# A change to a kernel

A Trainium2 kernel in raw Bass. Each change is traced through the code before it is run; then its result is given, and at the end why.

## The inputs

From the reference program:

~~~python
kernel_name = 'mk_hybrid_d1_jaxref_r4_891d67'
~~~

The reference program's inputs, by name, type and shape:

~~~text
L0_attn_a_x: float32 [8, 512, 256]
L0_attn_a_w_qkv: float32 [256, 3072]
L0_attn_a_w_out: float32 [1024, 256]
L0_attn_a_b_out: float32 [256]
L0_attn_b_w_aq: float32 [256, 8, 128]
L0_attn_b_w_ak: float32 [256, 8, 128]
L0_attn_b_w_av: float32 [256, 8, 128]
L0_attn_b_w_ao: float32 [8, 128, 256]
L0_ffn_norm_w: float32 [256]
L0_ffn_gate_w: float32 [8, 256]
L0_ffn_gate_b: float32 [8]
L0_ffn_mlp1_w: float32 [8, 512, 256]
L0_ffn_mlp1_b: float32 [8, 512]
L0_ffn_mlp2_w: float32 [8, 256, 256]
L0_ffn_mlp2_b: float32 [8, 256]
~~~

## The kernel

This version passes the check below. Parts that the changes do not touch are left out, as marked.

~~~python
from contextlib import ExitStack
import numpy as np
import concourse.bass as bass
from concourse import mybir
F32 = mybir.dt.float32
F32R = mybir.dt.float32r
I32 = mybir.dt.int32
U32 = mybir.dt.uint32
ALU = mybir.AluOpType
ACT = mybir.ActivationFunctionType
AX = mybir.AxisListType.X
NB, N, D = 8, 512, 256
TT = N // 128
NT = NB * TT
NU = NB * 8
# ... lines 16 to 36 left out
def program(nc, T):
    ctx = ExitStack()
    def sem(name):
        return ctx.enter_context(nc.semaphore(name))
    def dram(name, shape):
        return nc.dram_tensor(name, shape, F32).ap()
    with ctx:
# ... lines 44 to 85 left out
        on = sb("on", [128, NSP], F32R)
# ... lines 87 to 104 left out
        d_cst, v_mh, d_gw = sem("d_cst"), sem("v_mh"), sem("d_gw")
        d_wo = sem("d_wo")
        d_w1s, p_w1, d_w1o, d_w, d_w2 = (sem(n) for n in ("d_w1s", "p_w1", "d_w1o", "d_w", "d_w2"))
        r_ms, r_rk, r_op, r_sl, r_c = (sem(n) for n in ("r_ms", "r_rk", "r_op", "r_sl", "r_c"))
        d_sc, d_z, r_cn, r_tab, r_et, r_sel = (sem(n) for n in ("d_sc", "d_z", "r_cn", "r_tab", "r_et", "r_sel"))
        d_id, r_val, r_st, r_ls = (sem(n) for n in ("d_id", "r_val", "r_st", "r_ls"))
        d_g, f_x = [sem(f"d_g{i}") for i in range(4)], sem("f_x")
        a_whi, v_wlo = sem("a_whi"), sem("v_wlo")
        d_st = [sem(f"d_st{i}") for i in range(8)]
        d_b0, a_bh, v_bl, d_b1 = sem("d_b0"), sem("a_bh"), sem("v_bl"), sem("d_b1")
        class Phase:
            def __init__(self, s, nx):
                self.m_x, self.m_qk, self.m_v, self.m_s = (sem(n + s) for n in ("m_x", "m_qk", "m_v", "m_s"))
                self.m_t, self.m_o, self.m_y = (sem(n + s) for n in ("m_t", "m_o", "m_y"))
                self.m_h, self.m_lg = sem("m_h" + s), sem("m_lg" + s)
                self.a_xT, self.a_q, self.a_exp, self.a_pt = (sem(n + s) for n in ("a_xT", "a_q", "a_exp", "a_pt"))
                self.a_o = sem("a_o" + s)
                self.n_p = sem("n_p" + s)
                self.a_h, self.a_hT, self.a_ev = (sem(n + s) for n in ("a_h", "a_hT", "a_ev"))
                self.v_xT, self.v_mx, self.v_rc = (sem(n + s) for n in ("v_xT", "v_mx", "v_rc"))
                self.v_x1 = sem("v_x1" + s)
                self.v_st = [sem("v_st0" + s), sem("v_st1" + s)]
                self.v_xn, self.v_xl, self.v_lg = (sem(n + s) for n in ("v_xn", "v_xl", "v_lg"))
                self.v_top, self.v_w = sem("v_top" + s), sem("v_w" + s)
                self.p_rs = [sem("p_rs0" + s), sem("p_rs1" + s)]
                self.p_r2, self.p_xs = sem("p_r2" + s), sem("p_xs" + s)
                self.d_x = [sem(f"d_x{i}{s}") for i in range(nx)]
                self.d_h, self.d_r = sem("d_h" + s), sem("d_r" + s)
# ... lines 133 to 182 left out
        def route(e, q, ph, bt, piece):
# ... lines 184 to 202 left out
            else:
                e.wait_ge(r_op, 2 * s + 2)
                if s:
                    e.wait_ge(d_sc, 128 * s)
                e.tensor_copy(dI[:], dF[:]).then_inc(r_sl, 1)
        def put_ids(e, ph, bt, n):
            s = NB * ph + bt
            t, j = divmod(n, 2)
# ... lines 211 to 217 left out
            e.indirect_dma_start(slotD[ph], bass.IndirectOffsetOnAxis(ap=dI[:, t, j:j + 1], axis=0), cst[:, col:col + 1],
                                 None).then_inc(d_sc, 16)
        Gs = []
        def gather(e, ph, q, a):
            if a == 0:
                e.wait_ge(r_ls, 4 * ph + 2)
                e.wait_ge(q.d_h, 16 * K1)
                e.wait_ge(q.p_xs, NB - 2)
# ... lines 226 to 233 left out
        def fetch_ids(e, ph, k):
            e.wait_ge(d_sc, 128 * (NB * ph + (K1, NB)[k]))
# ... lines 236 to 309 left out
            elif piece == 15:
                e.wait_ge(r_tab, b + 13)
                e.tensor_tensor(dt[:], dt[:], tk[:, 0:E], ALU.subtract).then_inc(r_tab, 1)
        def pick(e, ph, k):
            n = (L1, L2)[k]
            e.wait_ge(r_sel, 2 * ph + k + 1)
            e.wait_ge(d_id, 16 * (2 * ph + k + 1))
            for h in range(2):
                i = e.matmul(bank[7][:, 64:64 + n], idT[:, h], Sel[:, h, 0:n], start=h == 0, stop=h == 1)
            i.then_inc(r_val, 1)
        def places(e, ph, k, piece):
            n, off, b = (L1, L2)[k], (0, L1)[k], 4 * (2 * ph + k)
            v, w = ls[:, 0, 0:n], ls[:, 1, 0:n]
            if piece == 0:
                e.wait_ge(r_val, 2 * ph + k + 1)
                e.tensor_copy(v, bank[7][:, 64:64 + n]).then_inc(r_st, 1)
            elif piece == 1:
                e.wait_ge(r_st, b + 1)
                e.tensor_scalar(pl[:, 0, 0:n], v, float(NT * 128), float(NT * 128), ALU.is_gt, ALU.mult).then_inc(r_st, 1)
            elif piece == 2:
                e.scalar_tensor_tensor(pl[:, 1, 0:n], v, 0.0, cst[:, C_PAD + off:C_PAD + off + n], ALU.is_equal,
                                       ALU.mult).then_inc(r_st, 1)
            elif piece == 3:
                e.tensor_scalar(w, v, -1.0, 0.0, ALU.add, ALU.max).then_inc(r_st, 1)
            elif piece == 4:
                e.wait_ge(r_st, b + 4)
                e.tensor_tensor(idx[:, off:off + n], w, pl[:, 0, 0:n], ALU.subtract).then_inc(r_ls, 1)
            else:
                e.scalar_tensor_tensor(place[:, off:off + n], v, -1.0, pl[:, 1, 0:n], ALU.add, ALU.add).then_inc(r_ls, 1)
        def attention_a():
            c = ExitStack()
# ... lines 341 to 347 stand in the diff
                Wh = b("Wh", [128, 2, 3072], F32R)
                Wl = b("Wl", [128, 2, 3072], F32R)
                reach(PB + 64 * 1024, "gap_0", c)
                W1h = W1A[:].rearrange("p x k n -> p x (k n)")
                xTh = b("xTh", [128, 2, 2, 512], F32R)
                xTl = b("xTl", [128, 2, 2, 512], F32R)
                QS, KS = (b(f"q{i}", [128, 2, 2, 512], F32R) for i in range(2))
                KL = b("q2", [128, 2, 2, 512], F32R)
                V = b("V", [128, 2, TT, 512])
                P = b("P", [128, 3, WIDE])
                PT = b("PT", [128, 2, WIDE])
                OT = b("OT", [128, 8, 512])
                tab = b("tab", [128, 512])
                q.spare = nc.sbuf_base + 2 * TT * D * 4
                X = b("X", [128, 3, TT, D])
                xn = b("xn", [128, TT, D])
                mn, rs, rc = (b(n, [128, 3, 4]) for n in ("mn", "rs", "rc"))
                sts, mvs, ves, rstds, hh, ss, r2, lg, v8, i8, if8, dv = gate_buffers(b)
                hT = stage
                def turned(bt, kc):
                    return 2 * bt + kc + 1
                def score(h, t):
                    o = bank[2 + (3 * h + min(3 - t, 2)) % 2]
                    return o[:, 256:384] if t == 0 else o[:, 0:(t + 1) * 128]
                def v_bank(g, t):
                    if g == 0:
                        return t % 2
                    return 1 if g % 2 and t == 3 else 7
                def flip(h, part):
                    return 3 * h + part
                def halves(u, j):
                    return 4 * u + 2 * j + 2
                def tensor(e):
# ... lines 381 to 393 left out
                    def proj_qk(u, j):
                        bt, p = divmod(u, 8)
# ... lines 396 to 401 left out
                        if j and u > 5 and u % 8 == 6:
                            e.wait_ge(v_v, u + 2)
                        elif u == 0:
                            e.wait_ge(v_v, 3 + j)
                        else:
                            e.wait_ge(v_q, halves(u - 1, j))
# ... lines 408 to 414 left out
                    def proj_v(g, t):
                        bt, half = divmod(g, 2)
# ... lines 417 to 422 left out
                        if g == 0 and t > 1:
                            e.wait_ge(v_v, t - 1)
                        elif g and v_bank(g, t) == 1:
                            e.wait_ge(v_q, halves(4 * g + 1, 1))
                        elif g and t:
                            e.wait_ge(v_v, 4 * g + t)
                        elif g % 2:
                            if bt + 1 < NB:
                                e.wait_ge(q.v_xT, turned(bt + 1, 1))
                            else:
                                e.wait_ge(r_tab, 1)
                        elif g > 2:
                            e.wait_ge(r_op, 2 * bt - 3)
                        elif g:
                            e.wait_ge(v_v, 4 * g - 1)
                        o, ts = bank[v_bank(g, t)][:], slice(t * 128, (t + 1) * 128)
                        for kc in range(2):
                            h, l = Wh[:, kc, c0:c0 + 512], Wl[:, kc, c0:c0 + 512]
                            e.matmul(o, xTh[:, bt % 2, kc, ts], h, start=kc == 0, stop=False)
                            e.matmul(o, xTh[:, bt % 2, kc, ts], l, start=False, stop=False)
                            i = e.matmul(o, xTl[:, bt % 2, kc, ts], h, start=False, stop=kc == 1)
                        i.then_inc(q.m_v, 1)
                    def scores(h, t):
                        u, hl = divmod(h, 2)
                        k = u % 2
                        w = (t + 1) * 128
                        ts = slice(t * 128, w)
                        o = score(h, t)
                        if h == 0 and t == 3:
                            e.wait_ge(v_kz, 2)
# ... lines 453 to 459 stand in the diff
                            e.wait_ge(q.v_mx, 4 * h)
                        elif t == 1:
                            e.wait_ge(q.v_mx, 4 * h + 1)
                        e.matmul(o, QS[:, k, hl, ts], KS[:, k, hl, 0:w], start=True, stop=False)
                        i = e.matmul(o, QS[:, k, hl, ts], KL[:, k, hl, 0:w], start=False, stop=True)
                        if t != 1:
                            i.then_inc(q.m_s, 1)
                    def turn_p(h, part):
                        n = flip(h, part)
                        o = bank[4 + n % 2]
                        if part == 0:
                            e.wait_ge(q.n_p, h + 1)
                        if n > 1:
                            e.wait_ge(q.a_pt, n - 1)
                        at = 0
                        for cc in PARTS[part]:
                            for t in range(cc, TT):
                                i = e.transpose(o[:, at:at + 128],
                                                P[:, h % 3, OFF[t] + cc * 128:OFF[t] + cc * 128 + 128], ident)
                                at += 128
                        i.then_inc(q.m_t, 1)
                    def attend(u):
                        g = u // 4
                        e.wait_ge(q.a_pt, 6 * u + 6)
                        if u % 4 == 0:
                            e.wait_ge(v_v, 4 * g + 4)
                        if u:
                            e.wait_ge(q.a_o, u)
                        for cc in range(TT):
                            w = 512 - cc * 128
# ... lines 490 to 494 left out
                    def outproj(bt, half):
                        if half:
                            e.wait_ge(q.v_x1, 2 * bt + 1)
                        else:
# ... lines 499 to 504 left out
                            else:
                                e.wait_ge(v_v, 8 * bt + 12)
# ... lines 507 to 515 left out
                    def gate_turn(bt, kc):
                        e.wait_ge(q.a_h, bt + 1)
                        if kc == 0:
                            e.wait_ge(q.v_x1, 2 * bt + 2)
                            e.wait_ge(q.v_xT, turned(min(bt + 2, NB - 1), 1))
                            if bt < NB - 1:
                                e.wait_ge(v_v, 8 * bt + 15)
# ... lines 523 to 547 left out
                    for u in range(NU):
                        bt, p = divmod(u, 8)
                        nx = bt + 1 < NB
                        for hl in range(2):
                            h = 2 * u + hl
                            if h + 2 < 2 * NU:
# ... lines 554 to 563 left out
                            if u + 2 + hl < NU:
# ... lines 565 to 578 left out
                                e.wait_ge(q.v_lg, bt)
                                if bt == NB - 1:
                                    e.wait_ge(r_st, 1)
                                rank(e, 0, bt - 1)
                            if p == 3 and bt and hl:
                                if bt == NB - 1:
                                    e.wait_ge(r_tab, 1)
                                gate_turn(bt - 1, 0)
                            if p == 4 and bt and hl == 0:
                                gate_turn(bt - 1, 1)
                        if p == 4 and bt:
                            gate_logits(bt - 1)
                        attend(u)
                    return outproj, gate_turn, gate_logits
                def scalar(e):
                    def split(n):
                        cn, kc = SPLIT[n]
                        cs = slice(cn * 512, (cn + 1) * 512)
                        if cn < 2:
                            e.wait_ge(p_qs, (0, 1, 6, 7).index(n) + 1)
                        else:
                            e.wait_ge(d_st[n % 8], 16 * (n // 8) + 16)
                        e.copy(Wh[:, kc, cs], OT[:, n % 8]).then_inc(a_whi, 1)
                    def x_high(bt, kc):
                        e.wait_ge(q.m_x, turned(bt, kc))
                        if bt > 1 and kc == 0:
                            e.wait_ge(q.m_qk, 16 * bt - 16)
                            e.wait_ge(q.m_v, 8 * bt - 8)
                        e.copy(xTh[:, bt % 2, kc], bank[7][:]).then_inc(q.a_xT, 1)
                    def high(u, j):
                        e.wait_ge(q.m_qk, 2 * u + j + 1)
# ... lines 610 to 616 stand in the diff
                    def exps(h):
                        pb = h % 3
                        e.wait_ge(q.v_mx, 4 * h + 4)
                        if h > 2:
                            e.wait_ge(q.v_rc, h - 2)
                        for t in range(TT):
                            ps = P[:, pb, OFF[t]:OFF[t] + (t + 1) * 128]
                            i = e.activation(ps, ps, ACT.Exp, bias=mn[:, pb, t:t + 1], scale=-1.0,
                                             accum_out=rs[:, pb, t:t + 1])
                        i.then_inc(q.a_exp, 1)
                    def copy_p(h, part):
                        n = flip(h, part)
                        cs = PARTS[part]
                        w = sum((TT - cc) * 128 for cc in cs)
                        e.wait_ge(q.m_t, n + 1)
                        if h > 1 and part == 0:
                            e.wait_ge(q.m_o, h // 2)
                        e.copy(PT[:, h % 2, PTO[cs[0]]:PTO[cs[0]] + w], bank[4 + n % 2][:, 0:w]).then_inc(q.a_pt, 1)
                    def heads(u):
                        e.wait_ge(q.m_o, u + 1)
                        if u == 0:
                            e.wait_ge(v_wlo, 12)
                        if u > 7:
                            e.wait_ge(q.m_y, 2 * (u // 8))
                        e.copy(OT[:, u % 8], bank[6][:]).then_inc(q.a_o, 1)
                    def gate_in(bt):
                        e.wait_ge(q.v_xl, 4 * bt + 4)
                        e.wait_ge(q.p_r2, 5 * bt + 5)
                        if bt:
                            e.wait_ge(q.d_h, 16 * bt)
                            e.wait_ge(q.m_h, 2 * bt)
# ... lines 648 to 676 left out
                    for u in range(NU):
                        bt, p = divmod(u, 8)
                        nx = bt + 1 < NB
                        for hl in range(2):
# ... lines 681 to 688 left out
                            if h + 2 < 2 * NU:
                                exps(h + 2)
                            if u + 2 + hl < NU:
# ... lines 692 to 700 left out
                def vector(e):
                    def split(n):
                        cn, kc = SPLIT[n]
                        cs = slice(cn * 512, (cn + 1) * 512)
# ... lines 705 to 708 left out
                        if t == 0 and w == 0:
                            e.wait_ge(q.d_x[bt % 3], 16 * (bt // 3) + 16)
                        elif t == 0:
                            e.wait_ge(q.v_x1, 2 * bt + 2)
                        e.bn_stats(sts[:, w, t], X[:, bt % 3, t]).then_inc(q.v_st[w], 1)
                    def gather_stats(w, bt):
                        e.wait_ge(q.v_st[w], 5 * bt + 4)
                        for t in range(TT):
                            i = e.bn_aggr(mvs[:, w, t], sts[:, w, t])
                        i.then_inc(q.v_st[w], 1)
                    def normal(w, bt, t):
                        if t == 0:
                            e.wait_ge(q.p_rs[w], 2 * bt + 2)
                            if w == 0 and bt > 2:
                                e.wait_ge(q.d_r, 16 * bt - 32)
                            elif w:
                                e.wait_ge(q.m_x, turned(min(bt + 1, NB - 1), 1))
                                if bt > NB - 3:
                                    e.wait_ge(q.d_r, 16 * bt)
                        e.tensor_scalar(xn[:, t], X[:, bt % 3, t], mvs[:, w, t, 0:1], rstds[:, w, t:t + 1],
                                        ALU.subtract, ALU.mult).then_inc((q.v_xn, q.v_xl)[w], 1)
                    def x_low(bt, kc):
                        e.wait_ge(q.a_xT, turned(bt, kc))
                        e.tensor_tensor(xTl[:, bt % 2, kc], bank[7][:], xTh[:, bt % 2, kc].bitcast(F32),
                                        ALU.subtract).then_inc(q.v_xT, 1)
                    def low(u, j):
                        k = u % 2
                        for hl in range(2):
                            own, other = (slice(64 * i, 64 * i + 64) for i in (hl, 1 - hl))
                            H = (QS, KS)[j][own, k, hl]
# ... lines 739 to 744 stand in the diff
                            e.wait_ge(q.m_o, 4 * g - 4)
                        e.tensor_copy(V[:, g % 2, t], bank[v_bank(g, t)][:]).then_inc(v_v, 1)
                    def maxima(h, t):
                        pb, w = h % 3, (t + 1) * 128
                        e.wait_ge(q.m_s, 3 * h + min(4 - t, 3))
                        if h > 2 and t == 3:
                            e.wait_ge(q.m_t, flip(h - 3, 3))
                        if h == 0 and t == 3:
                            e.wait_ge(d_tab, 16)
                        e.tensor_tensor_reduce(out=P[:, pb, OFF[t]:OFF[t] + w], in0=score(h, t),
                                               in1=tab[:, 512 - w:512], scale=-SLOPES[h % 16], scalar=3e38, op0=ALU.add,
                                               op1=ALU.min, accum_out=mn[:, pb, t:t + 1]).then_inc(q.v_mx, 1)
                    def invert(h):
                        e.wait_ge(q.a_exp, h + 1)
                        if h > 2:
                            e.wait_ge(q.n_p, h - 2)
                        e.reciprocal(rc[:, h % 3], rs[:, h % 3]).then_inc(q.v_rc, 1)
                    def residual(bt, half):
                        k = bt % 3
                        e.wait_ge(q.m_y, 2 * bt + half + 1)
                        e.wait_ge(p_xb, 4 * bt + 4)
                        xh = X[:, k, 2 * half:2 * half + 2]
                        e.tensor_tensor(xh, bank[7][:].rearrange("p (t d) -> p t d", t=2), xh,
                                        ALU.add).then_inc(q.v_x1, 1)
                    AT_LIST = (15, 16, 17, 22, 23, 24, 25, 26, 27, 28, 33, 34, 35, 36, 37, 38)
                    def gate_norm():
                        e.wait_ge(d_gw, 48)
                        e.tensor_tensor(gw[:], gw[:], nw[:].rearrange("p (k a) -> p k a", a=1).broadcast_to([128, 2, E]),
                                        ALU.mult).then_inc(v_gw, 1)
                    def norm_w1(i):
# ... lines 775 to 777 left out
                    def between(u, s):
                        bt, p = divmod(u, 8)
# ... lines 780 to 801 left out
                            elif at in (60, 61, 62):
                                route(e, q, 0, bt - 1, at - 58)
                        if bt == NB - 1:
                            if at in AT_LIST:
                                listing(e, 0, 0, AT_LIST.index(at))
                            elif at in (55, 56, 57, 58, 59, 60):
                                places(e, 0, 0, at - 55)
                        if bt + 1 < NB:
                            if at in (0, 1, 2, 3):
                                stats(0, bt + 1, at)
                            elif at == 4:
                                gather_stats(0, bt + 1)
                            elif at in (10, 11, 12, 13):
                                normal(0, bt + 1, at - 10)
                    e.memset(mhalf[:], -0.5).then_inc(v_mh, 1)
                    e.memset(idT[:], 0.0).then_inc(v_z, 1)
                    e.memset(KL[64:128, :, 0].bitcast(F32), 0.0).then_inc(v_kz, 1)
                    e.memset(KL[0:64, :, 1].bitcast(F32), 0.0).then_inc(v_kz, 1)
                    e.wait_ge(d_cst, 32)
                    for t in range(TT):
                        stats(0, 0, t)
                    gather_stats(0, 0)
                    for t in range(TT):
                        normal(0, 0, t)
                    x_low(0, 0)
                    x_low(0, 1)
                    for n in range(6):
                        split(n)
                    for t in range(TT):
                        v_copy(0, t)
                    low(0, 0)
# ... lines 833 to 838 stand in the diff
                    for n in range(6, 12):
                        split(n)
                    e.wait_ge(a_bh, 1)
                    e.tensor_tensor(bl[:], stage[:, 0, 0:48], bh[:].bitcast(F32), ALU.subtract).then_inc(v_bl, 1)
                    e.memset(ones[:], 1.0)
                    e.memset(Sz[:], 0.0)
                    e.memset(tk[:], 0.0)
                    invert(0)
                    gate_norm()
                    for u in range(NU):
                        bt, p = divmod(u, 8)
                        nx = bt + 1 < NB
                        for hl in range(2):
                            h = 2 * u + hl
                            n = h + 2
                            if n < 2 * NU:
                                for t in (3, 2, 1, 0):
                                    maxima(n, t)
                                    if t == 3:
                                        invert(h + 1)
                                    between(u, 4 * hl + 3 - t)
                            elif hl == 0:
                                invert(h + 1)
                            if u + 2 < NU:
                                low(u + 2, hl)
                            if u % 4 > 1 and u // 4 + 1 < 16:
                                v_copy(u // 4 + 1, 2 * (u % 4 - 2) + hl)
                            if p == 1 and nx:
# ... lines 867 to 872 stand in the diff
                        between(u, 9)
                    return residual, stats, gather_stats, normal, (lg, v8, i8, if8, dv)
                def gpsimd(e):
                    def deviation(w, bt):
                        e.wait_ge(q.v_st[w], 5 * bt + 5)
                        e.tensor_scalar(ves[:, w], mvs[:, w, :, 1], 1e-5, None, ALU.add).then_inc(q.p_rs[w], 1)
                        e.wait_ge(q.p_rs[w], 2 * bt + 1)
                        e.tensor_tensor(rstds[:, w], ves[:, w], mhalf[:], ALU.pow).then_inc(q.p_rs[w], 1)
                    def add_bias(bt, t):
                        if t == 0:
                            e.wait_ge(q.v_xn, 4 * bt + 4)
                        e.tensor_tensor(X[:, bt % 3, t], X[:, bt % 3, t], bout[:], ALU.add).then_inc(p_xb, 1)
                    def scale_q(n):
                        e.wait_ge(d_st[n], 16)
                        e.tensor_tensor(OT[:, n], OT[:, n], PT[:, n // 6, 0:512], ALU.mult).then_inc(p_qs, 1)
                    def split_w1(i):
                        k = W1_ORDER[i]
                        raw, H = stage[:].rearrange("p a b -> p (a b)"), W1h[:, k % W1_STAY]
                        e.wait_ge(v_w1, 2 * i + 2)
# ... lines 892 to 929 stand in the diff
                            i = e.tensor_tensor(ps, ps, rc[:, h % 3, t:t + 1].broadcast_to([128, w]), ALU.mult)
                        i.then_inc(q.n_p, 1)
                    def mean_square(bt):
                        e.wait_ge(q.p_rs[1], 2 * bt + 2)
                        e.tensor_tensor(ss[:], mvs[:, 1, :, 1], rstds[:, 1], ALU.mult).then_inc(q.p_r2, 1)
                        e.wait_ge(q.p_r2, 5 * bt + 1)
                        e.tensor_tensor(ss[:], ss[:], rstds[:, 1], ALU.mult).then_inc(q.p_r2, 1)
                        e.wait_ge(q.p_r2, 5 * bt + 2)
                        e.tensor_scalar(ss[:], ss[:], EPS, None, ALU.add).then_inc(q.p_r2, 1)
                        if bt:
                            e.wait_ge(q.a_h, bt)
                        e.wait_ge(q.p_r2, 5 * bt + 3)
                        e.tensor_tensor(r2[:], ss[:], mhalf[:], ALU.pow).then_inc(q.p_r2, 2)
                    def residual(bt):
                        e.wait_ge(q.a_h, bt + 1)
                        e.tensor_tensor(xn[:], X[:, bt % 3], xn[:], ALU.add).then_inc(q.p_xs, 1)
                    for i in range(16):
                        e.memset(PT[:, i // 8, 64 * (i % 8):64 * (i % 8) + 64], 0.125 / SLOPES[i])
                    e.wait_ge(d_cst, 32)
                    e.wait_ge(v_mh, 1)
                    deviation(0, 0)
                    scale_q(0)
                    scale_q(1)
                    scale_q(6)
# ... lines 954 to 967 stand in the diff
                        else:
                            scale(2 * u + 2)
                        if p == 3 and bt:
                            residual(bt - 1)
                        if p == 1 and bt:
                            deviation(1, bt - 1)
                            mean_square(bt - 1)
                        if p == 0 and bt + 1 < NB:
                            deviation(0, bt + 1)
                        if 1 < p < 6 and bt + 1 < NB:
                            add_bias(bt + 1, p - 2)
                        if bt == 0:
                            split_w1(u)
                        if p == 7 and bt and bt + 1 < NB:
                            for n in range(4):
                                put_ids(e, 0, bt - 1, n)
                        if p == 0 and bt > 1:
                            for n in range(4, 8):
                                put_ids(e, 0, bt - 2, n)
                    return deviation, mean_square, residual
                def sync(e):
                    def store(bt):
                        e.wait_ge(q.a_h, bt + 1)
                        e.dma_start(hDv[0][bt], hh[:]).then_inc(q.d_h, 16)
                        e.wait_ge(q.p_xs, bt + 1)
                        e.dma_start(rDv[0][bt], xn[:]).then_inc(q.d_r, 16)
                    e.dma_start(cst[:], T["c_cst"]).then_inc(d_cst, 16)
                    e.dma_start(bout[:], T["b_out"].partition_broadcast(128)).then_inc(d_cst, 16)
                    e.dma_start(X[:, 0], T["x"][0].rearrange("(t p) d -> p t d", p=128)).then_inc(q.d_x[0], 16)
                    for n in range(12):
# ... lines 998 to 1016 left out
                    for bt in range(NB):
# ... lines 1018 to 1021 left out
                        for n in (1, 2) if bt == 0 else (bt + 2,) if bt + 2 < NB else ():
                            if bt:
                                e.wait_ge(q.p_xs, bt)
                            e.dma_start(X[:, n % 3], T["x"][n].rearrange("(t p) d -> p t d", p=128)).then_inc(q.d_x[n % 3], 16)
                        if bt == 0:
                            e.wait_ge(d_b1, 32)
                            for i, k in enumerate(W1_ORDER):
# ... lines 1029 to 1031 left out
                                e.wait_ge(p_w1, 2 * i + 2)
                                e.dma_start(w1hD[:, k], W1h[:, k % W1_STAY].bitcast(F32)).then_inc(d_w1o, 16)
                                e.dma_start(w1lD[:, k], stage[:].rearrange("p a b -> p (a b)")).then_inc(d_w1o, 16)
                    e.wait_ge(q.m_qk, 2 * NU)
# ... lines 1036 to 1038 left out
        def attention_b(experts_finals, q_a):
# ... lines 1040 to 1043 left out
            a_v, v_rp, p_rf, p_lo = sem("a_v"), sem("v_rp"), sem("p_rf"), sem("p_lo")
            d_tab, d_yg, v_cb = sem("d_tabb"), sem("d_yg"), sem("v_cb")
            a_yw, p_cb = sem("a_yw"), sem("p_cb")
            q.p_lo = p_lo
            with c:
# ... lines 1049 to 1076 left out
                def tensor(e):
# ... lines 1078 to 1091 left out
                    def proj_qk(u, j):
                        bt, p = divmod(u, 8)
# ... lines 1094 to 1108 left out
                    def proj_v(g, t):
                        bt, half = divmod(g, 2)
# ... lines 1111 to 1120 left out
                        o, ts = bank[t % 2][:], slice(t * 128, (t + 1) * 128)
# ... lines 1122 to 1133 left out
                    def scores(u, t):
                        k = u % 2
                        w = (t + 1) * 128
                        ts = slice(t * 128, w)
                        o = score(u, t)
                        if t == 3:
                            e.wait_ge(q.a_q, 2 * u + 2)
# ... lines 1141 to 1150 left out
                        if t != 1:
                            i.then_inc(q.m_s, 1)
                    def turn_p(u, part):
                        n = 3 * u + part
                        o = bank[4 + n % 2]
                        if part == 0:
                            e.wait_ge(q.n_p, u + 1)
# ... lines 1158 to 1219 left out
                    for u in range(NU):
                        bt, p = divmod(u, 8)
                        nx = bt + 1 < NB
                        if u + 1 < NU:
# ... lines 1224 to 1247 left out
                        if u + 3 < NU:
# ... lines 1249 to 1267 left out
                def scalar(e):
# ... lines 1269 to 1274 left out
                    def high(u):
                        for j, H in enumerate((Qh, Kh)):
                            e.wait_ge(p_rf, 2 * u + j + 1)
                            if u > 1 and j == 0:
                                e.wait_ge(q.m_s, 3 * u - 3)
                            e.copy(H[:, u % 2], rf[:, j]).then_inc(q.a_q, 1)
# ... lines 1281 to 1297 left out
                    def scale(u):
# ... lines 1299 to 1302 left out
                        i.then_inc(q.n_p, 1)
# ... lines 1304 to 1316 left out
                    def gate_in(bt):
                        e.wait_ge(q.v_xl, 4 * bt + 4)
                        e.wait_ge(q.p_r2, 5 * bt + 5)
# ... lines 1320 to 1350 left out
                    for u in range(NU):
                        bt, p = divmod(u, 8)
# ... lines 1353 to 1358 left out
                        if u and u + 2 < NU:
                            high(u + 2)
                        v = u + 3 < NU and (u + 3) % 4 == 0
                        if v:
                            v_copy((u + 3) // 4, 0)
                        if u + 1 < NU:
# ... lines 1365 to 1367 left out
                        if u + 1 < NU:
# ... lines 1369 to 1374 left out
                        if u + 1 < NU:
# ... lines 1376 to 1390 left out
                def vector(e):
                    def combine(bt, n):
                        t, j = divmod(n, 2)
# ... lines 1394 to 1415 left out
                    def normal(w, bt, t):
                        if t == 0:
                            e.wait_ge(q.p_rs[w], 2 * bt + 2)
# ... lines 1419 to 1438 left out
                    def maxima(u, t):
                        pb, w = u % 2, (t + 1) * 128
                        e.wait_ge(q.m_s, 3 * u + min(4 - t, 3))
# ... lines 1442 to 1446 left out
                    def invert(u):
                        e.wait_ge(q.a_exp, u + 1)
                        if u > 1:
                            e.wait_ge(q.n_p, u - 1)
# ... lines 1451 to 1457 left out
                    def between(u, s):
                        bt, p = divmod(u, 8)
# ... lines 1460 to 1517 left out
                    for u in range(NU):
                        bt, p = divmod(u, 8)
                        nx = bt + 1 < NB
                        if u + 1 < NU:
# ... lines 1522 to 1533 left out
                        if u + 1 < NU and (v or u + 3 >= NU):
                            invert(u + 1)
                        if u + 3 < NU:
# ... lines 1537 to 1547 left out
                def gpsimd(e):
                    def deviation(w, bt):
                        e.wait_ge(q.v_st[w], 5 * bt + 5)
                        e.tensor_scalar(ves[:, w], mvs[:, w, :, 1], 1e-5, None, ALU.add).then_inc(q.p_rs[w], 1)
                        e.wait_ge(q.p_rs[w], 2 * bt + 1)
                        e.tensor_tensor(rstds[:, w], ves[:, w], mhalf[:], ALU.pow).then_inc(q.p_rs[w], 1)
                    def mean_square(bt):
                        e.wait_ge(q.p_rs[1], 2 * bt + 2)
                        e.tensor_tensor(ss[:], mvs[:, 1, :, 1], rstds[:, 1], ALU.mult).then_inc(q.p_r2, 1)
                        e.wait_ge(q.p_r2, 5 * bt + 1)
                        e.tensor_tensor(ss[:], ss[:], rstds[:, 1], ALU.mult).then_inc(q.p_r2, 1)
                        e.wait_ge(q.p_r2, 5 * bt + 2)
                        e.tensor_scalar(ss[:], ss[:], EPS, None, ALU.add).then_inc(q.p_r2, 1)
                        if bt:
                            e.wait_ge(q.a_h, bt)
                        e.wait_ge(q.p_r2, 5 * bt + 3)
                        e.tensor_tensor(r2[:], ss[:], mhalf[:], ALU.pow).then_inc(q.p_r2, 2)
                    def residual(bt):
                        e.wait_ge(q.a_h, bt + 1)
                        e.tensor_tensor(xl[:], X[:, bt % 3], xl[:], ALU.add).then_inc(q.p_xs, 1)
# ... lines 1568 to 1576 left out
                    def rope(u, j):
                        e.wait_ge(v_rp, 2 * u + j + 1)
                        if u:
                            e.wait_ge(q.a_q, 2 * (u - 1) + j + 1)
                            e.wait_ge(p_lo, 2 * (u - 1) + j + 1)
                        e.tensor_tensor(rf[:, j], rp[:, j, 0], rp[:, j, 1], ALU.add).then_inc(p_rf, 1)
                    def low(u):
                        for j, (H, L) in enumerate(((Qh, Ql), (Kh, Kl))):
                            e.wait_ge(q.a_q, 2 * u + j + 1)
                            if u > 1 and j == 0:
                                e.wait_ge(q.m_s, 3 * u - 3)
# ... lines 1588 to 1596 left out
                    for u in range(NU):
                        bt, p = divmod(u, 8)
                        if u and u + 2 < NU:
# ... lines 1600 to 1613 left out
                        if u + 3 < NU:
# ... lines 1615 to 1618 left out
                        if u == NU - 1:
# ... lines 1620 to 1635 left out
                def fetch_x(e, bt):
                    if bt > 2:
                        e.wait_ge(q.p_xs, bt - 2)
                    e.dma_start(X[:, bt % 3], rDv[0][bt]).then_inc(q.d_x[bt % 3], 16)
                def sync(e):
                    def store(bt):
                        e.wait_ge(q.a_h, bt + 1)
                        e.dma_start(hDv[1][bt], hh[:]).then_inc(q.d_h, 16)
                        e.wait_ge(q.p_xs, bt + 1)
                        e.dma_start(rDv[1][bt], xl[:]).then_inc(q.d_r, 16)
                    e.wait_ge(q_a.m_y, 2 * NB)
                    e.wait_ge(q_a.p_xs, NB)
# ... lines 1648 to 1665 left out
        d_br, v_bz = sem("d_br"), sem("v_bz")
        d_y = [sem(f"d_y{i}") for i in range(2)]
        a_fx, v_fx, f_up, v_gl, a_sg, v_ac = (
            sem(n) for n in ("a_fx", "v_fx", "f_up", "v_gl", "a_sg", "v_ac"))
        f_a, a_at, f_dn, a_y = (sem(n) for n in ("f_a", "a_at", "f_dn", "a_y"))
        d_end, a_fin, v_fin, d_xr = (sem(n) for n in ("d_end", "a_fin", "v_fin", "d_xr"))
        def experts(ph, q):
# ... lines 1673 to 1678 left out
            with c:
# ... lines 1680 to 1709 left out
                def scores_over(e):
                    e.wait_ge(q.m_s, (6, 3)[ph] * NU)
                    e.wait_ge(q.v_mx, (8, 4)[ph] * NU)
                    e.wait_ge(q.m_x, 2 * NB)
                def tensor(e, late):
                    outproj, gate_turn, gate_logits = late
                    def flip_x(a):
                        o = bank[2]
                        e.wait_ge(d_g[a % 4], 16 * (ph * ((NS + 3 - a % 4) // 4) + a // 4 + 1))
                        if a == 0:
                            e.wait_ge(q.v_mx, (8, 4)[ph] * NU)
# ... lines 1721 to 1725 left out
                    def up(a):
                        k, o = a % 2, bank[a % 2]
                        if a == 0:
                            e.wait_ge(r_et, 2 * ph + 1)
                            e.wait_ge(p_w1, 2 * E)
# ... lines 1731 to 1755 left out
                    def down(a):
                        k, o = a % 2, bank[4 + a % 2][:, 0:D]
                        if a == 0:
                            e.wait_ge(d_w2, 16 * ph + 16)
                            e.wait_ge(q.a_pt, (6, 3)[ph] * NU)
# ... lines 1761 to 1799 left out
                def scalar(e, late):
# ... lines 1801 to 1825 left out
                    def split(n):
                        cn, kc = SPLIT[n]
                        cs = slice(cn * 512, (cn + 1) * 512)
                        if n == 0:
                            e.wait_ge(q.m_o, NU)
# ... lines 1831 to 1864 left out
                def vector(e, late):
# ... lines 1866 to 1884 left out
                    def split(n):
                        cn, kc = SPLIT[n]
                        cs = slice(cn * 512, (cn + 1) * 512)
# ... lines 1888 to 1971 left out
                def sync(e, store):
# ... lines 1973 to 1978 left out
                    else:
                        e.wait_ge(q.m_qk, 2 * NU)
                        e.dma_start(flat(W1l[:]), w1lD).then_inc(d_w, 16)
                        e.dma_start(W2[:], T["w2"]).then_inc(d_w2, 16)
                        e.wait_ge(q.a_q, 2 * NU)
                        e.wait_ge(q.p_lo, 2 * NU)
# ... lines 1985 to 2006 left out
                    if last:
                        e.wait_ge(q.p_xs, NB)
# ... lines 2009 to 2081 left out
    seen = (c[None, :] - 384) <= p[:, None]
# ... lines 2083 to 2131 left out
~~~

## The check

Each version is built for the chip and then run in the instruction-level simulator with its race detector on. The run must end, and the outputs must be finite and agree with the reference within bounds. A version can fail by a data race, a semaphore race, a deadlock, NaN or inf, wrong values, a read of memory that it has not written, or a refusal by the build. The simulator fills memory that was never written with NaN and refuses most reads of bytes that still belong to an earlier tile.

## Change 1, to the kernel above

~~~diff
--- before.py
+++ after.py
@@ -341,7 +341,7 @@
             def b(name, shape, dt=F32):
                 return sb(f"{name}_0", shape, dt, c)
             q = Phase("", 3)
-            v_q, v_v, p_kd, p_xb, v_kz = (sem(n) for n in ("v_q", "v_v", "p_kd", "p_xb", "v_kz"))
+            v_q, v_v, v_kd, p_xb, v_kz = (sem(n) for n in ("v_q", "v_v", "v_kd", "p_xb", "v_kz"))
             v_z, v_gw, v_w1 = sem("v_z"), sem("v_gw"), sem("v_w1")
             d_tab, p_qs = sem("d_tab"), sem("p_qs")
             with c:
@@ -453,7 +453,7 @@
                         if t == 3 and hl == 0:
                             e.wait_ge(q.a_q, halves(u, 1))
                             e.wait_ge(v_q, halves(u, 1))
-                            e.wait_ge(p_kd, 2 * u + 2)
+                            e.wait_ge(v_kd, 2 * u + 2)
                         if t == 3 and h:
                             e.wait_ge(q.v_mx, 4 * h - 2)
                         elif t == 2 and h:
@@ -610,7 +610,7 @@
                         if u > 1:
                             e.wait_ge(q.m_s, 6 * u - 6)
                             if j:
-                                e.wait_ge(p_kd, 2 * u - 2)
+                                e.wait_ge(v_kd, 2 * u - 2)
                         for hl in range(2):
                             own = slice(64 * hl, 64 * hl + 64)
                             e.copy((QS, KS)[j][own, u % 2, hl], bank[j][own, :]).then_inc(q.a_q, 1)
@@ -739,6 +739,13 @@
                             L = KL[own, k, hl] if j else QS[other, k, hl]
                             e.wait_ge(q.a_q, halves(u, j) - 1 + hl)
                             e.tensor_tensor(L, bank[j][own, :], H.bitcast(F32), ALU.subtract).then_inc(v_q, 1)
+                    def copy_k(u):
+                        if u > 1:
+                            e.wait_ge(q.m_s, 6 * u - 6)
+                        for hl in range(2):
+                            own, other = (slice(64 * i, 64 * i + 64) for i in (hl, 1 - hl))
+                            e.wait_ge(q.a_q, 4 * u + 3 + hl)
+                            e.tensor_copy(KS[other, u % 2, hl], KS[own, u % 2, hl].bitcast(F32)).then_inc(v_kd, 1)
                     def v_copy(g, t):
                         e.wait_ge(q.m_v, 4 * g + t + 1)
                         if g > 1 and t == 0:
@@ -833,6 +840,8 @@
                     low(0, 1)
                     low(1, 0)
                     low(1, 1)
+                    copy_k(0)
+                    copy_k(1)
                     for h in range(2):
                         for t in (3, 2, 1, 0):
                             maxima(h, t)
@@ -867,6 +876,8 @@
                                 x_low(bt + 1, hl)
                             if p == 0 and bt:
                                 residual(bt - 1, hl)
+                        if u + 2 < NU:
+                            copy_k(u + 2)
                         if bt == 0:
                             norm_w1(p)
                         between(u, 8)
@@ -892,38 +903,8 @@
                         e.tensor_copy(H, raw).then_inc(p_w1, 1)
                         e.wait_ge(p_w1, 2 * i + 1)
                         e.tensor_tensor(raw.bitcast(F32R), raw, H.bitcast(F32), ALU.subtract).then_inc(p_w1, 1)
-                    def copy_k(u):
-                        bt, p = divmod(u - 2, 8)
-                        if u == 0:
-                            e.wait_ge(p_xb, 4)
-                            e.wait_ge(p_qs, 4)
-                        elif p == 1 and bt + 1 < NB:
-                            e.wait_ge(q.p_rs[0], 2 * bt + 4)
-                        elif p == 2 and bt > 0:
-                            e.wait_ge(q.p_r2, 5 * bt)
-                        elif p == 4 and bt > 0:
-                            e.wait_ge(q.p_xs, bt)
-                        if 2 < p < 7 and bt + 1 < NB:
-                            e.wait_ge(p_xb, 4 * bt + 2 + p)
-                        if p == 0 and bt > 1:
-                            e.wait_ge(d_sc, 128 * bt - 192)
-                        elif p == 1 and bt > 1:
-                            e.wait_ge(d_sc, 128 * bt - 128)
-                        if 2 < u < 11:
-                            e.wait_ge(p_w1, 2 * (u - 2))
-                        if u > 1:
-                            e.wait_ge(q.m_s, 6 * u - 6)
-                        for hl in range(2):
-                            own, other = (slice(64 * i, 64 * i + 64) for i in (hl, 1 - hl))
-                            if u or hl:
-                                e.wait_ge(p_kd, 2 * u + hl)
-                            if u > 1 and hl == 0:
-                                e.wait_ge(q.n_p, 2 * u - 2)
-                            e.wait_ge(q.a_q, 4 * u + 3 + hl)
-                            e.tensor_copy(KS[other, u % 2, hl], KS[own, u % 2, hl].bitcast(F32)).then_inc(p_kd, 1)
                     def scale(h):
                         e.wait_ge(q.v_rc, h + 1)
-                        e.wait_ge(p_kd, 2 * min((h + 4) // 2, NU))
                         for t in range(TT):
                             w = (t + 1) * 128
                             ps = P[:, h % 3, OFF[t]:OFF[t] + w]
@@ -954,14 +935,10 @@
                     scale_q(7)
                     for t in range(TT):
                         add_bias(0, t)
-                    copy_k(0)
-                    copy_k(1)
                     scale(0)
                     for u in range(NU):
                         bt, p = divmod(u, 8)
                         scale(2 * u + 1)
-                        if u + 2 < NU:
-                            copy_k(u + 2)
                         if u == NU - 1:
                             for a in range(4):
                                 gather(e, 0, q, a)
~~~

### Trace

1. Hunks in order.
 - `p_kd` is replaced by `v_kd` in attention_a, so the number of semaphores is unchanged.
 - `scores` waits `v_kd >= 2u+2` at t=3, hl=0.
 - Scalar `high(u, 1)` waits `v_kd >= 2u-2`.
 - Vector gains `copy_k(u)`: KS[own] to KS[other], +1 per half, behind `m_s` and `a_q` waits.
 - Vector calls `copy_k(0)` and `copy_k(1)` after `low(1, 1)`, and `copy_k(u + 2)` after each trip's hl loop.
 - Pool loses `copy_k` with its waits on p_xb, p_qs, p_rs, p_r2, p_xs, d_sc, p_w1, m_s, p_kd, n_p and a_q. It also loses the `p_kd` wait in `scale` and the calls.

2. Operand legality. The copy reads 64 partitions of KS as F32 and writes the other 64 as F32R, all in SBUF. `low(u, 0)` on Vector already writes `QS[other, k, hl]` from the `own` half, so the partition shift and the F32R output both occur there. The source was written as F32R, so copying it changes no values. There is one input, so the copy cannot be the instruction with two SBUF inputs in different quadrants from which the Trainium skill's VectorE hang starts.

3. Is KS[own] written before the copy reads it? `high(u, 0)` brings a_q to 4u+2, and `high(u, 1)` to 4u+3 and 4u+4. The copy waits 4u+3+hl. For u=0 these are 3 and 4, for u=1 7 and 8, for u=30 123 and 124, for u=63 255 and 256. Each half is covered.

4. Does the copy overwrite KS while TensorE reads it? Slot u%2 was last read by the scores of unit u-2. m_s gains 3 per head, 6 per unit, so `6*u - 6` means units 0..u-2 are complete: u=2 gives 6, u=63 gives 372. The t=1 score carries no increment, but the t=0 one after it does, and the skill's PSUM page says matmuls complete in program order. Closed.

5. Does scalar overwrite KS[own] while the copy or `low` reads it? `high(u, 1)` waits `v_kd >= 2u-2`, the end of `copy_k(u-2)`: u=2 needs 2, u=3 needs 4, u=63 needs 124. The read by `low(u-2, 1)` is counted in v_q, which scores waits on before m_s rises, and `high` waits for m_s. Both readers are held.

6. Does TensorE see the copy? `scores(2u, 3)` waits 2u+2: 2 for u=0, 4 for u=1, 128 for u=63. Total increments are 2*64 = 128. Only Vector increments v_kd, in its strict FIFO, in unit order. No other increment can meet the wait.

7. Deadlock at the start. Vector runs `low(0,*)`, `low(1,*)`, then `copy_k(0)`. If TensorE issued `scores(0, 3)` before `proj_qk(1, 1)`, the new wait would close a cycle. The old program already needed `low(1, 1)` before `maxima(0, 3)`, and `scores(0, 1)` waits `v_mx >= 1`. So both projections must precede `scores(0, 1)`. Only a placement between t=3 and t=1 would be newly fatal, and the TensorE prologue is left out. No printed line puts them there.
 `copy_k(1)` waits a_q 8, exactly what `low(1, 1)` has just waited for.

8. Deadlock in the loop. In trip u, `copy_k(u+2)` waits m_s 6u+6, already needed by Vector's `maxima(2u+1, ...)`, and a_q 4u+12, already met by `low(u+2, 1)`. So the copy adds no waiting of its own. Does its place after `v_copy`, `x_low` and `residual` hurt?
 TensorE needs `v_kd >= 2u+6` at `scores(2u+4, 3)` in trip u+1. Vector in trip u, hl=1 may wait for m_v, a_xT or m_y. Take u=3: `v_copy(1, 3)` needs `proj_v(1, 3)`, which waits v_q for `low(5, 1)`, issued just before it on Vector. If that projection stood in TensorE trip 3, there is no cycle. If it stood after `scores(10, 3)` there would be one.
 The old code forced it before `scores(10, 1)`, since that waits `v_mx >= 41`, from Vector's trip 4. The window is therefore only t=3 to t=1.
 The same test holds for u=8: `residual(0, 1)` needs `outproj(0, 1)`, which waits v_x1 1 from hl=0 of the same trip. It also holds for u=1 with `x_low(1, 1)`. The TensorE loop body is left out; the printed guards match placement in the same trip.
 Last trips: copies end at u=61 with `copy_k(63)`, and none is missing.

9. What did the removed Pool waits protect? The old copy crossed Q7 cores, and the skill's GPSIMD page says consecutive Pool instructions are no barrier between cores. Waits around the copy served that crossing. With it gone, the remaining Pool work is taken item by item. `scale`, `add_bias`, `scale_q`, `split_w1` and `residual` use the same partitions for input and output. Each core therefore stays on its own partitions there, and the crossing does not arise among them.

10. Did other engines rely on facts carried by p_kd?
 - X: vector `residual` waits `p_xb >= 4bt+4` itself, and the X load waits p_xs.
 - rstds: `normal` waits p_rs.
 - r2: `gate_in` waits p_r2.
 - Wh: `split` waits p_qs.
 - W1: sync waits p_w1.
 - xn: `normal` waits d_r, which follows p_xs.
 - P: transposes wait n_p, and maxima waits m_t.
 - rc: `invert` waits n_p.
 - PT, multiplied by `scale_q`, is overwritten by `copy_p(0, 0)` after m_t, after n_p 1, from a later Pool instruction whose completion needs every core to have passed scale_q.
 - dI: `route` waits d_sc 128*s before rewriting.

11. Gathers at u=63 used to follow Pool waits on m_s and a_q. Their destination seems to be `q.spare = nc.sbuf_base + 2 * TT * D * 4`, taken just before X, thus X[:, 2], last used by bt=5. The printed `e.wait_ge(q.p_xs, NB - 2)` is 6, the end of `residual(5)`. That wait remains and does not depend on KS. Further gather lines are left out.

12. Weighing. Data, values and semaphore counts all close on printed lines. The riskiest new access is the Vector write of KS[other] over scores still in flight, closed by `e.wait_ge(q.m_s, 6 * u - 6)`. The remaining doubt is a cycle through the late place of the copy in the Vector trip, possible only for an unusual order in unprinted TensorE lines. The forecast is that the version passes.

Verdict before the run: it passes the check (chance of passing: 83 in 100).

### Result

The version passed the check.

## Why change 1 passed

A near version failed with a data race:

~~~text
RaceCondition: Serialization hazard (Pool instruction with Q7 core 4 reading SBUF partitions 64-79 then Pool instruction with Q7 core 0 reading SBUF partitions 64-79): the earlier instruction completes at semaphore $114 >= 64 and engine Pool has only waited for $114 >= 0 when the current instruction issues; two Q7 cores both reading, or both writing, the same 16 SBUF partitions at the same time can corrupt data and hang the Pool engine (seen on trn2 hardware). Make the Pool engine wait for the earlier instruction's completion before it issues the current one.
Earlier instruction:
[cut]
~~~

From that version to this one (the hunks that bear on the fault; one other is left out):

~~~diff
--- before.py
+++ after.py
@@ -454,5 +454,5 @@
                             e.wait_ge(q.a_q, halves(u, 1))
                             e.wait_ge(v_q, halves(u, 1))
-                            e.wait_ge(p_kd, 2 * u + 2)
+                            e.wait_ge(v_kd, 2 * u + 2)
                         if t == 3 and h:
                             e.wait_ge(q.v_mx, 4 * h - 2)
@@ -611,5 +611,5 @@
                             e.wait_ge(q.m_s, 6 * u - 6)
                             if j:
-                                e.wait_ge(p_kd, 2 * u - 2)
+                                e.wait_ge(v_kd, 2 * u - 2)
                         for hl in range(2):
                             own = slice(64 * hl, 64 * hl + 64)
@@ -740,4 +740,11 @@
                             e.wait_ge(q.a_q, halves(u, j) - 1 + hl)
                             e.tensor_tensor(L, bank[j][own, :], H.bitcast(F32), ALU.subtract).then_inc(v_q, 1)
+                    def copy_k(u):
+                        if u > 1:
+                            e.wait_ge(q.m_s, 6 * u - 6)
+                        for hl in range(2):
+                            own, other = (slice(64 * i, 64 * i + 64) for i in (hl, 1 - hl))
+                            e.wait_ge(q.a_q, 4 * u + 3 + hl)
+                            e.tensor_copy(KS[other, u % 2, hl], KS[own, u % 2, hl].bitcast(F32)).then_inc(v_kd, 1)
                     def v_copy(g, t):
                         e.wait_ge(q.m_v, 4 * g + t + 1)
@@ -834,4 +841,6 @@
                     low(1, 0)
                     low(1, 1)
+                    copy_k(0)
+                    copy_k(1)
                     for h in range(2):
                         for t in (3, 2, 1, 0):
@@ -868,4 +877,6 @@
                             if p == 0 and bt:
                                 residual(bt - 1, hl)
+                        if u + 2 < NU:
+                            copy_k(u + 2)
                         if bt == 0:
                             norm_w1(p)
@@ -893,32 +904,6 @@
                         e.wait_ge(p_w1, 2 * i + 1)
                         e.tensor_tensor(raw.bitcast(F32R), raw, H.bitcast(F32), ALU.subtract).then_inc(p_w1, 1)
-                    def copy_k(u):
-                        bt, p = divmod(u - 2, 8)
-                        if u == 0:
-                            e.wait_ge(p_xb, 4)
-                            e.wait_ge(p_qs, 4)
-                        elif p == 1 and bt + 1 < NB:
-                            e.wait_ge(q.p_rs[0], 2 * bt + 4)
-                        elif p == 2 and bt > 0:
-                            e.wait_ge(q.p_r2, 5 * bt)
-                        elif p == 4 and bt > 0:
-                            e.wait_ge(q.p_xs, bt)
-                        if 2 < p < 7 and bt + 1 < NB:
-                            e.wait_ge(p_xb, 4 * bt + 2 + p)
-                        if 2 < u < 11:
-                            e.wait_ge(p_w1, 2 * (u - 2))
-                        if u > 1:
-                            e.wait_ge(q.m_s, 6 * u - 6)
-                        for hl in range(2):
-                            own, other = (slice(64 * i, 64 * i + 64) for i in (hl, 1 - hl))
-                            if u or hl:
-                                e.wait_ge(p_kd, 2 * u + hl)
-                            if u > 1 and hl == 0:
-                                e.wait_ge(q.n_p, 2 * u - 2)
-                            e.wait_ge(q.a_q, 4 * u + 3 + hl)
-                            e.tensor_copy(KS[other, u % 2, hl], KS[own, u % 2, hl].bitcast(F32)).then_inc(p_kd, 1)
                     def scale(h):
                         e.wait_ge(q.v_rc, h + 1)
-                        e.wait_ge(p_kd, 2 * min((h + 4) // 2, NU))
                         for t in range(TT):
                             w = (t + 1) * 128
@@ -951,12 +936,8 @@
                     for t in range(TT):
                         add_bias(0, t)
-                    copy_k(0)
-                    copy_k(1)
                     scale(0)
                     for u in range(NU):
                         bt, p = divmod(u, 8)
                         scale(2 * u + 1)
-                        if u + 2 < NU:
-                            copy_k(u + 2)
                         if u == NU - 1:
                             for a in range(4):
~~~

Most of the long Pool wait list guarded a change of Q7 core. Per the settled rule, a Pool compute instruction counts cores from its operand's start partition. `KS[own, ...]` with hl=1 starts at partition 64, so core 0 reads partitions 64-79, which core 4 reads in Pool work starting at 0.

The near version differs exactly there: its Pool `copy_k` lacked the two `d_sc` waits. The four `put_ids(e, 0, 0, n)` issued at u=15 bring `d_sc` to 64. At u=16 comes `copy_k(18)`, where divmod(16, 8) is (2, 0) and the passing kernel's `128 * bt - 192` is 64, the message's number. The message's listing is cut, so this pair is likely. The next wait, `128 * bt - 128`, gives 128 for n=4 to 7.

Here the copy is on Vector, and no printed Pool compute instruction in attention_a starts at 64. The hazard therefore has no second party, and the waits could go with the copy. The message states the hazard and shows core 0 at partitions 64-79; the GPSIMD page gives only the start-0 map and the lack of a barrier between cores.

On Vector, KS is held by `e.wait_ge(q.m_s, 6 * u - 6)`, `e.wait_ge(q.a_q, 4 * u + 3 + hl)`, and `v_kd` in `scores` and `high`.

On a chip. No chip run of this version is shown, and a pass in the simulator leaves that open.

The trace in hindsight. The forecast was right. Step 9 decided it: with the copy gone from Pool, the core crossing is gone. It named stale data between cores, and not two cores reading the same 16 partitions, and its item list omits `put_ids`, `gather`, `deviation` and `mean_square`. `put_ids` is the party the near run likely caught. Steps 3 to 6 recount correctly: 255 and 256, 372, 124, 128. Steps 7 and 8 left open a cycle through unprinted TensorE order, and step 11 rested partly on left-out gather lines; the pass settles the cycle for the build as simulated, and no race was reported at the gathers.

To carry over. When a Pool instruction starting at partition 64 loses waits, list every Pool neighbour with another start partition, indirect DMAs included, and check which completion wait or explicit drain separates each pair.
